# A change to a kernel

A Trainium2 kernel in raw Bass. Each change is traced through the code before it is run; then its result is given, and at the end why.

## The inputs

From the reference program:

~~~python
kernel_name = 'mk_perceiver_d1_seqx_r2_f9faf3'
~~~

The reference program's inputs, by name, type and shape:

~~~text
x: float32 [16, 64, 512]
ctx_1024: float32 [16, 512, 512]
L0_xattn_Wq: float32 [512, 1024]
L0_xattn_bq: float32 [1024]
L0_xattn_Wk: float32 [512, 1024]
L0_xattn_bk: float32 [1024]
L0_xattn_Wv: float32 [512, 1024]
L0_xattn_bv: float32 [1024]
L0_xattn_Wo: float32 [1024, 512]
L0_xattn_bo: float32 [512]
L0_xattn_ln_gamma: float32 [512]
L0_xattn_ln_beta: float32 [512]
L0_attn_Wq: float32 [512, 512]
L0_attn_bq: float32 [512]
L0_attn_Wk: float32 [512, 512]
L0_attn_bk: float32 [512]
L0_attn_Wv: float32 [512, 512]
L0_attn_bv: float32 [512]
L0_attn_Wo: float32 [512, 512]
L0_attn_bo: float32 [512]
L0_ffn_W1: float32 [8, 512, 2048]
L0_ffn_b1: float32 [8, 2048]
L0_ffn_W2: float32 [8, 2048, 512]
L0_ffn_b2: float32 [8, 512]
L0_ffn_Wr: float32 [512, 8]
L0_ffn_br: float32 [8]
~~~

## The kernel

This version passes the check below. Parts that the changes do not touch are left out, as marked.

~~~python
from contextlib import ExitStack
import numpy as np
import concourse.bass as bass
from concourse import mybir
F32 = mybir.dt.float32
F32R = mybir.dt.float32r
BF16 = mybir.dt.bfloat16
U32 = mybir.dt.uint32
I32 = mybir.dt.int32
ALU = mybir.AluOpType
ACT = mybir.ActivationFunctionType
AX = mybir.AxisListType.X
KB = 1024
P = 128
def perceiver_block(nc, a, out):
    B, TB, D = 16, 64, 512
    T = B * TB
    NT = T // P
    KD = D // P
# ... lines 20 to 24 left out
    H2, HD2 = 16, 32
    E, HID = 8, 2048
    NI = HID // P
    EPS = 1e-5
    SCALE1 = HD1 ** -0.5
    SCALE2 = HD2 ** -0.5
    with ExitStack() as stack:
        base = -(-nc.sbuf_base // 64) * 64
        def place(name, kb, shape, dt=F32):
            return nc.alloc_sbuf_tensor_at(name, shape, dt, offset=base + int(kb * KB))
        psum = stack.enter_context(nc.psum_tensor("psum", [P, 8, 512], F32))
        bank = [psum[:, i, :] for i in range(8)]
        small_at = [0]
        def small(name, shape, dt=F32):
            kb = small_at[0]
            n = int(np.prod(shape[1:])) * (2 if dt == BF16 else 4)
            small_at[0] += -(-n // 32) / 32
            assert small_at[0] <= 3
            return place(name, kb, shape, dt)
# ... lines 44 to 50 left out
        rstd = small("rstd", [P, NT])
        nmr = small("nmr", [P, NT])
        bst = small("bst", [P, 4, 6])
        mv2 = small("mv2", [P, 4, 2])
# ... lines 55 to 61 stand in the diff
        maskc = small("maskc", [P, NT, E], BF16)
        c0 = 3
# ... lines 64 to 80 left out
        x1 = place("x1", c0 + 32, [P, NT, D])
# ... lines 82 to 87 left out
        nxall = place("nxall", c0, [P, 2 * KD, T], F32R)
        Wa = [[place(f"Wa{w}{i}", o + 16 + 16 * w + 8 * i, [P, KD, D], F32R) for i in range(2)] for w in range(4)]
        s0 = c0 + 48
        absb = [place(f"absb{w}", s0 + 2 * w, [P, D]) for w in range(4)]
        cosb = place("cosb", s0 + 8, [P, D])
        sinb = place("sinb", s0 + 10, [P, D])
        nx2 = place("nx2", s0 + 12, [P, D])
        wrp = place("wrp", s0 + 14, [P, KD, P])
        r0 = s0 + 16
        x2c = place("x2c", s0 + 20, [P, KD, P])
# ... lines 98 to 111 stand in the diff
        SLOTS = E * T
        table = nc.dram_tensor("route_table", (2 * SLOTS, 2), U32).ap()
        x2n_dram = nc.dram_tensor("x2n_rows", (T + CH * P, D), F32).ap()
        before = place("before", r0, [P, P], BF16)
# ... lines 116 to 138 left out
        def sem(name):
            return stack.enter_context(nc.semaphore(name))
        def split_pairs(lhs, rhs):
            return [p for (lh, ll), (rh, rl) in zip(lhs, rhs) for p in ((lh, rh), (lh, rl), (ll, rh))]
        def pair(x, *idx):
            return (x[0][idx], x[1][idx])
        def wide(v):
            return v.unsqueeze(2).to_broadcast([P, 8, TB])
# ... lines 147 to 150 left out
        w12 = a["W12"]
        L_WQ, L_CTX0, L_WV, L_WK, L_CTX, L_WO, L_WA, L_E = 0, 4, 6, 10, 14, 44, 48, 56
# ... lines 153 to 156 left out
        def w_load(q, i):
            return L_E + q * NI + i
# ... lines 159 to 171 left out
        pT_psum, pT_done, o_psum, o_done = (sem(n) for n in ("pT_psum", "pT_done", "o_psum", "o_done"))
        c_vectors_in = sem("c_vectors_in")
        xr_loaded = [sem(f"xr_loaded{r}") for r in range(2)]
        oT_hi, oT_lo, c_res, c_bias, c_beta = (sem(n) for n in ("oT_hi", "oT_lo", "c_res", "c_bias", "c_beta"))
# ... lines 176 to 189 stand in the diff
        spares_in, e_in, count_psum, count_done = sem("spares_in"), sem("e_in"), sem("count_psum"), sem("count_done")
        listed = [sem(f"listed{e_}") for e_ in range(E)]
        gathered = sem("gathered")
        xgT_psum, xgT_hi, xgT_lo = sem("xgT_psum"), sem("xgT_hi"), sem("xgT_lo")
# ... lines 194 to 202 left out
        def d_on(i, k):
            return 0 <= i - k < NT
        def ahead(i):
            return range(4 * (i - NT), 4 * (i - NT) + 4) if NT <= i < NT + 2 else ()
        def sync_program(sp):
            def fetch(n, src):
                r = raw_of[n]
                dst = raw[r][:] if len(src.shape) == 2 else raw[r][:].rearrange("p (a b) -> p a b", a=src.shape[1])
                if raw_turn[n]:
                    sp.wait_ge(split_done[r], raw_turn[n])
                sp.dma_start(dst, src).then_inc(raw_loaded[r], 16)
# ... lines 214 to 245 left out
            for t in range(NT):
                w, c = divmod(t, 2)
                src = a[("aWq", "aWk", "aWv", "aWo")[w]].rearrange("(k p) n -> p k n", p=P)
                fetch(L_WA + t, src[:, 2 * c:2 * c + 2, :])
                if t == 1:
# ... lines 251 to 254 left out
                    sp.dma_start(brb[:], a["br"].partition_broadcast(P)).then_inc(r_in, 16)
                    sp.wait_ge(router_zero, 1)
                    sp.dma_start(wrp[:, :, 0:E], a["Wr"].rearrange("(k p) e -> p k e", p=P)).then_inc(r_in, 16)
                if t + 1 < NT:
# ... lines 259 to 297 stand in the diff
                    sp.wait_ge(out_seeded, SEEDS)
                fetch(w_load(0, i), w12[0, i])
# ... lines 300 to 308 left out
        def store_seed(sp, t):
            sp.wait_ge(acc_done, t + 1)
            sp.dma_start(out[t * P:(t + 1) * P, :], x1[:, t, :]).then_inc(out_seeded, 16)
            if t < CH:
                sp.dma_start(out[T + t * P:T + (t + 1) * P, :], x1[:, t, :]).then_inc(out_seeded, 16)
        SEEDS = 16 * (NT + CH)
        def tensor_program(pe):
            def products(dst, pairs):
                for n, (l, r) in enumerate(pairs):
                    mm = pe.matmul(dst, l, r, start=n == 0, stop=n == len(pairs) - 1)
                return mm
            def transposes(dst, srcs):
                for n, s in enumerate(srcs):
                    mm = pe.transpose(dst[:, n * P:(n + 1) * P], s, ident[:])
                return mm
            def loaded(*loads):
                for n in loads:
                    pe.wait_ge(split_done[raw_of[n]], raw_turn[n] + 1)
# ... lines 327 to 413 left out
            def c_product(t):
# ... lines 415 to 420 left out
                products(bank[r], split_pairs([pair(oT[r], slice(None), j) for j in range(NJ)],
                                              [pair(Wo, slice(None), j) for j in range(NJ)])).then_inc(c_psum, 1)
            def c_normal(t):
                pe.wait_ge(nx_done, t + 1)
# ... lines 425 to 495 stand in the diff
                if t:
                    pe.wait_ge(acc_done, t)
                transposes(bank[7], [nx2[:, k * P:(k + 1) * P] for k in range(KD)]).then_inc(x2T_psum, 1)
            def logits(t):
                if t == 0:
                    pe.wait_ge(r_in, 32)
                pe.wait_ge(x2T_done, t + 1)
                products(bank[7][:, 0:P], [(x2c[:, k, :], wrp[:, k, :]) for k in range(KD)]).then_inc(lg_psum, 1)
            def seed_turn(t):
                pe.wait_ge(route_step, 9 * t + 9)
                pe.wait_ge(slot_step, 7 * t + 1)
                if t == NT - 1:
                    pe.wait_ge(count_done, 2)
                pe.transpose(bank[7][0:E, 0:P], entry_w[:, t, :, 1], ident[:]).then_inc(wT_psum, 1)
            def rank(t):
                if t == 0:
                    pe.wait_ge(e_in, 96)
                pe.wait_ge(route_step, 9 * t + 5)
                pe.wait_ge(seen, t + 1)
                pe.matmul(bank[7][:, 256:256 + E], before[:], maskb[:, t, :], start=True, stop=False)
                pe.matmul(bank[7][:, 256:256 + E], ones[:], maskc[:, t, :], start=False, stop=True).then_inc(rank_psum, 1)
# ... lines 517 to 530 stand in the diff
                    if t:
                        pe.wait_ge(p2T_done, 2 * (t - 1) + w + 1)
                    elif w == 0:
# ... lines 534 to 579 stand in the diff
            mm.then_inc(count_psum, 1)
            seed_turn(NT - 1)
            seed(NT - 1)
# ... lines 583 to 590 left out
            def up(q, i, width):
# ... lines 592 to 595 left out
                if n >= 3:
# ... lines 597 to 603 stand in the diff
                                     [(rows[0][:, k], rows[1][:, k]) for k in range(KD)])).then_inc(h_psum, 1)
            def down(q, i, width):
# ... lines 606 to 608 left out
                if i == 0 and q:
# ... lines 610 to 616 stand in the diff
                                       start=i == 0 and m == 0, stop=i == NI - 1 and m == 2)
                mm.then_inc(y_psum, 1)
# ... lines 619 to 643 left out
        def vector_program(v):
# ... lines 645 to 743 left out
            def shift(ring, pow_done, n, done):
                m, r = mv2[:, ring, :], rstd2[:, ring, :]
                v.wait_ge(pow_done, n + 1)
                v.scalar_tensor_tensor(r[:, 1:2], m[:, 0:1], -1.0, r[:, 0:1], ALU.mult, ALU.mult).then_inc(done, 1)
            def c_scale(t):
# ... lines 749 to 756 left out
                row_stats(x1[:, t, :], 2 + r, x1_stat, t, (x1_done, t + 1))
            def nxT_low(t):
# ... lines 759 to 764 stand in the diff
                    v.wait_ge(d_vectors_in, 96)
# ... lines 766 to 780 stand in the diff
                    oT_low(t + 1)
                if 0 <= t - 2 < NT:
# ... lines 783 to 790 stand in the diff
                    v.wait_ge(c_bias, t + 1)
# ... lines 792 to 814 stand in the diff
                v.wait_ge(lg_psum, t + 1)
                if t:
                    v.wait_ge(route_step, first)
# ... lines 818 to 836 left out
            def take_rank(t):
                v.wait_ge(rank_psum, t + 1)
                if t:
                    v.wait_ge(slot_step, 7 * t)
                v.tensor_copy(rank_i[:], bank[7][:, 256:256 + E]).then_inc(slot_step, 1)
            def list_rows(t):
# ... lines 843 to 856 left out
                v.tensor_tensor(slot[:, t, :], slot_f[:], spare[:, t, :], ALU.add).then_inc(slot_step, 1)
            def take_seed(t):
# ... lines 859 to 917 stand in the diff
            v.tensor_reduce(count[:, E:E + 1], bank[7][:, 272:272 + E], AX, ALU.max).then_inc(count_done, 1)
            list_rows(NT - 1)
            take_seed(NT - 1)
            def rows_low(q, c):
                src = bank[7].rearrange("p (k z) -> p k z", k=KD)
                hi, lo = (x[:, :, c * P:(c + 1) * P] for x in xgT[q % 2])
# ... lines 924 to 928 left out
            def job(q, width, more):
                for i in range(NI + LAG + 1):
                    n = NI * q + i
                    if i < NI:
                        hi, lo = (x[:, 0:width] for x in hs[n % 3])
# ... lines 934 to 966 left out
        def scalar_program(s):
# ... lines 968 to 1093 left out
                    residual(t + 1)
            def slot_left(i):
# ... lines 1096 to 1117 stand in the diff
                    s.wait_ge(lg_psum, NT)
                    s.wait_ge(x2T_psum, NT)
                    s.wait_ge(x2n_stored, 16 * NT)
                    s.wait_ge(rope_done, 2 * NT)
                    s.wait_ge(qkT_psum, 2 * NT)
            def split_ahead(i, part):
# ... lines 1124 to 1202 stand in the diff
                if c == 0 and q >= 2:
                    s.wait_ge(h_psum, NI * (q - 1))
                elif c == 0:
# ... lines 1206 to 1267 left out
        def gpsimd_program(g):
# ... lines 1269 to 1273 left out
            def power(x, done, ready, n):
                g.wait_ge(ready, n)
                g.tensor_tensor(x, x, mhalf[:, 0:x.shape[1]], ALU.pow).then_inc(done, 1)
# ... lines 1277 to 1304 left out
            for t in range(NT + 2):
                if t < NT:
                    w, c = divmod(t, 2)
# ... lines 1308 to 1321 stand in the diff
                    power(rstd2[:, t % 2, 0:1], ya_pow, ya_stat, 3 * t + 3)
            def list_rows(t, experts):
# ... lines 1324 to 1329 left out
            def split_ahead(i, part):
# ... lines 1331 to 1362 stand in the diff
                            table[T * e_:T * (e_ + 1), :].rearrange("(p c) two -> p (c two)", p=P)).then_inc(listed[e_], 16)
# ... lines 1364 to 1405 left out
            with g.If(rows_of[E] > WIDE):
# ... lines 1407 to 1415 stand in the diff
        block.vector(vector_program)
        block.scalar(scalar_program)
        block.gpsimd(gpsimd_program)
def rope_tables():
# ... lines 1420 to 1424 left out
    sin = np.zeros((128, hd), np.float32)
# ... lines 1426 to 1448 left out
def kernel(**inputs):
# ... lines 1450 to 1452 left out
    E, D, HID = g["L0_ffn_W1"].shape
    cols = lambda v: np.ascontiguousarray(v.reshape(-1, 128).T)
    cos, sin = rope_tables()
# ... lines 1456 to 1473 left out
    rows = g["x"].shape[0] * g["x"].shape[1]
# ... lines 1475 to 1478 left out
~~~

## The check

Each version is built for the chip and then run in the instruction-level simulator with its race detector on. The run must end, and the outputs must be finite and agree with the reference within bounds. A version can fail by a data race, a semaphore race, a deadlock, NaN or inf, wrong values, a read of memory that it has not written, or a refusal by the build. The simulator fills memory that was never written with NaN and refuses most reads of bytes that still belong to an earlier tile. The race detector takes semaphore waits and drains, with what follows from them, as order. Queue order serves between TensorE's matmuls and transposes, except in the row-tile case below; on another engine it does not order a compute instruction's write after an earlier compute instruction's read, whatever the distance. It also counts as data races, when nothing orders them, two engines on one PSUM bank and 32-partition quadrant, reads included; two matmuls from different row tiles of one tiling mode into one bank and quadrant; and two Pool instructions in which different Q7 cores both read or both write the same 16 partitions, the cores being counted from each operand's start partition. A wait on an engine's compute instruction covers its earlier compute instructions. Most reads of SBUF or PSUM bytes last written under another tensor's name are refused, padding included.

## Change 1, to the kernel above

~~~diff
--- before.py
+++ after.py
@@ -55,7 +55,7 @@
         rstd2 = small("rstd2", [P, 4, 2])
         mhalf = small("mhalf", [P, 2])
         smn, ssum, srec = (small(n, [P, 3]) for n in ("smn", "ssum", "srec"))
-        mx2, sm2, rc2 = (small(n, [P, 2, 8]) for n in ("mx2", "sm2", "rc2"))
+        mx2, nm2, sm2, rc2 = (small(n, [P, 2, 8]) for n in ("mx2", "nm2", "sm2", "rc2"))
         brb = small("brb", [P, E])
         rt = small("rt", [P, 6, E])
         maskb = small("maskb", [P, NT, E], BF16)
@@ -98,14 +98,11 @@
         qk = [place(f"qk{w}", s0 + 22 + 2 * w, [P, D]) for w in range(2)]
         rtmp = [place(f"rtmp{w}", s0 + 26 + 2 * w, [P, D]) for w in range(2)]
         vn = [place(f"vn{r}", s0 + 30 + 2 * r, [P, D]) for r in range(2)]
-        kT2 = [place(f"kT2{r}", s0 + 34 + 2 * r, [P, KD, P]) for r in range(2)]
+        qT2 = place("qT2", s0 + 34, [P, KD, P])
+        kT2 = place("kT2", s0 + 36, [P, KD, P])
         P2 = [place(f"P2{r}", s0 + 38 + 2 * r, [P, 8, TB]) for r in range(2)]
         PT2 = [place(f"PT2{r}", s0 + 42 + 2 * r, [P, D]) for r in range(2)]
-        s1 = o
-        qbd2 = [place(f"qbd2{r}", s1 + 8 * r, [P, 2, 8, P]) for r in range(2)]
         s2 = o + 80
-        Vbd = [place(f"Vbd{r}", s2 + 4 * r, [P, 2, 4, P]) for r in range(2)]
-        o2f = place("o2f", s2 + 8, [P, 4, P])
         o2 = [place(f"o2{i}", s2 + 10 + 2 * i, [P, 4, P], F32R) for i in range(2)]
         NARROW, MIDDLE, WIDE = 256, 384, 512
         CH = WIDE // P
@@ -176,14 +173,13 @@
         c_psum, c_sum, ya_stat, ya_pow, c_norm = (sem(n) for n in ("c_psum", "c_sum", "ya_stat", "ya_pow", "c_norm"))
         x1_done, x1_stat, x1_pow, x1_shift = (sem(n) for n in ("x1_done", "x1_stat", "x1_pow", "x1_shift"))
         nx_done, nxT_psum, nxT_hi, nxT_lo = (sem(n) for n in ("nx_done", "nxT_psum", "nxT_hi", "nxT_lo"))
-        d_vectors_in, r_in, router_zero, d_zero = (sem(n) for n in ("d_vectors_in", "r_in", "router_zero", "d_zero"))
+        d_vectors_in, r_in, router_zero = (sem(n) for n in ("d_vectors_in", "r_in", "router_zero"))
         qkv_psum, qk_done, rope_sin, rope_cos, rope_done = (sem(n) for n in ("qkv_psum", "qk_done", "rope_sin", "rope_cos", "rope_done"))
         v2_done = sem("v2_done")
-        vbd_loaded = [sem(f"vbd_loaded{r}") for r in range(2)]
-        qkT_psum, qbd2_done, kT2_done = sem("qkT_psum"), sem("qbd2_done"), sem("kT2_done")
-        s2_psum, s2_max, s2_shift, s2_exp, s2_sum, p2_done = (sem(n) for n in ("s2_psum", "s2_max", "s2_shift", "s2_exp", "s2_sum", "p2_done"))
-        p2T_psum, p2T_done, o2_psum, o2_copy, o2_hi, o2_lo = (sem(n) for n in ("p2T_psum", "p2T_done", "o2_psum", "o2_copy", "o2_hi", "o2_lo"))
-        x1_bias, d_psum, x2_done, x2_stat, x2_pow, x2_shift = (sem(n) for n in ("x1_bias", "d_psum", "x2_done", "x2_stat", "x2_pow", "x2_shift"))
+        qkT_psum, qT2_done, kT2_done = sem("qkT_psum"), sem("qT2_done"), sem("kT2_done")
+        s2_psum, s2_max, s2_exp, s2_recip, p2_done = (sem(n) for n in ("s2_psum", "s2_max", "s2_exp", "s2_recip", "p2_done"))
+        p2T_psum, p2T_done, o2_psum, o2_hi, o2_lo = (sem(n) for n in ("p2T_psum", "p2T_done", "o2_psum", "o2_hi", "o2_lo"))
+        x1_bias, d_psum, x2_done, x2_stat, x2_pow = (sem(n) for n in ("x1_bias", "d_psum", "x2_done", "x2_stat", "x2_pow"))
         e_norm, x2n_stored, x2T_psum, x2T_done, lg_psum = (sem(n) for n in ("e_norm", "x2n_stored", "x2T_psum", "x2T_done", "lg_psum"))
         route_step, route_exp, seen, rank_psum, slot_step = (sem(n) for n in ("route_step", "route_exp", "seen", "rank_psum", "slot_step"))
         wT_psum, wT_done, seed_psum, acc_done, out_seeded = (sem(n) for n in ("wT_psum", "wT_done", "seed_psum", "acc_done", "out_seeded"))
@@ -259,39 +255,24 @@
                     residual(t + 1)
             for i in range(3):
                 fetch(w_load(0, i), w12[0, i])
-            for i in range(NT + 3):
+            for i in range(NT + 2):
                 if i == 1:
                     sp.wait_ge(x1_done, NT)
                     sp.wait_ge(c_psum, NT)
                     sp.wait_ge(nxT_psum, NT)
                     for dst, name in ((b2s, "b2"), (before, "before"), (ones, "ones"), (entry, "entry"), (slot_base, "slot_base"), (spare, "spare")):
                         sp.dma_start(dst[:], a[name]).then_inc(e_in, 16)
-                if i == NT + 1:
-                    sp.wait_ge(e_norm, NT)
-                    sp.dma_start(x2n_dram[(NT - 1) * P:NT * P, :], nx2[:]).then_inc(x2n_stored, 16)
+                if d_on(i, 3):
+                    store_seed(sp, i - 3)
                 for n in ahead(i)[0:2]:
                     fetch(w_load(0, n + 3), w12[0, n + 3])
-                if d_on(i, 0):
-                    t, r = i, i % 2
-                    sp.wait_ge(v2_done, t + 1)
-                    sp.wait_ge(d_zero, 4)
-                    if t >= 2:
-                        sp.wait_ge(o2_psum, 2 * (t - 2) + 2)
-                    for b2 in range(2):
-                        for j2 in range(2):
-                            sp.dma_start(Vbd[r][64 * j2:64 * j2 + 64, b2, :, 64 * j2:64 * j2 + 64],
-                                         vn[r][64 * b2:64 * b2 + 64, :].rearrange("p (j z) -> p j z", j=4)[:, :, 64 * j2:64 * j2 + 64]
-                                         ).then_inc(vbd_loaded[r], 16)
-                for n in ahead(i)[2:3]:
-                    fetch(w_load(0, n + 3), w12[0, n + 3])
-                if d_on(i, 3) and i - 3 < NT - 1:
-                    store_seed(sp, i - 3)
-                if d_on(i, 2) and i < NT + 1:
+                if d_on(i, 2):
                     t = i - 2
                     sp.wait_ge(e_norm, t + 1)
                     sp.dma_start(x2n_dram[t * P:(t + 1) * P, :], nx2[:]).then_inc(x2n_stored, 16)
-                for n in ahead(i)[3:4]:
+                for n in ahead(i)[2:4]:
                     fetch(w_load(0, n + 3), w12[0, n + 3])
+            store_seed(sp, NT - 2)
             store_seed(sp, NT - 1)
             for i in range(11, NI):
                 if i == 13:
@@ -425,71 +406,55 @@
                 if t >= 2:
                     pe.wait_ge(nxT_lo, t - 1)
                 transposes(bank[2 + t % 2], [nxc[:, k * P:(k + 1) * P] for k in range(KD)]).then_inc(nxT_psum, 1)
-            def score_pairs(t, b2):
-                r = t % 2
-                return [(bank[5 + b2][:, j * TB:(j + 1) * TB], qbd2[r][:, b2, j, :], kT2[r][:, j // 2, b2 * TB:(b2 + 1) * TB])
-                        for j in range(8)]
-            def d_products(w, t, ts):
-                big, narrow = [], []
-                if t is not None:
-                    rows = slice(t * P, (t + 1) * P)
-                    big = split_pairs([(nxall[:, k, rows], nxall[:, KD + k, rows]) for k in range(KD)],
-                                      [pair(Wa[w], slice(None), k) for k in range(KD)])
-                    pe.wait_ge(nxT_lo, t + 1)
-                    if t == 0:
-                        loaded(L_WA + 2 * w, L_WA + 2 * w + 1)
-                    if w == 0 and t == 0:
-                        pe.wait_ge(c_sum, NT - 1)
-                    elif w == 0 and t == 1:
-                        pe.wait_ge(qk_done, 1)
-                    elif w == 0:
-                        pe.wait_ge(qk_done, 2 * (t - 1) + 1)
-                        if t >= 3:
-                            pe.wait_ge(x2_done, t - 2)
-                    elif w == 1 and t == 0:
-                        pe.wait_ge(c_sum, NT)
-                    elif w == 1:
-                        pe.wait_ge(qk_done, 2 * (t - 1) + 2)
-                        if t >= 2:
-                            pe.wait_ge(o2_copy, 4 * (t - 1))
-                    elif t == 0:
+            def project(t, w):
+                rows = slice(t * P, (t + 1) * P)
+                pe.wait_ge(nxT_lo, t + 1)
+                if t == 0:
+                    loaded(L_WA + 2 * w, L_WA + 2 * w + 1)
+                    if w < 2:
+                        pe.wait_ge(c_sum, NT - 1 + w)
+                    else:
                         pe.wait_ge(nxT_lo, NT - 1)
-                    else:
-                        pe.wait_ge(v2_done, t)
-                        if t >= 2:
-                            pe.wait_ge(o2_copy, 4 * (t - 1))
-                if ts is not None:
-                    narrow = score_pairs(ts, w)
-                    pe.wait_ge(qbd2_done, 4 * ts + 4)
-                    pe.wait_ge(kT2_done, ts + 1)
-                    if ts:
-                        pe.wait_ge(s2_shift, 2 * (ts - 1) + w + 1)
-                for n in range(max(len(big), len(narrow))):
-                    if n < len(big):
-                        mm = pe.matmul(bank[w], *big[n], start=n == 0, stop=n == len(big) - 1)
-                        if n == len(big) - 1:
-                            mm.then_inc(qkv_psum, 1)
-                    if n < len(narrow):
-                        mm = pe.matmul(*narrow[n], start=True, stop=True)
-                        if n == len(narrow) - 1:
-                            mm.then_inc(s2_psum, 1)
+                elif w == 0:
+                    pe.wait_ge(qk_done, 2 * t - 1)
+                    if t >= 2:
+                        pe.wait_ge(o2_lo, t - 1)
+                elif w == 1:
+                    pe.wait_ge(qk_done, 2 * t)
+                    if t >= 2:
+                        pe.wait_ge(x2_done, t - 1)
+                else:
+                    pe.wait_ge(v2_done, t)
+                products(bank[w], split_pairs([(nxall[:, k, rows], nxall[:, KD + k, rows]) for k in range(KD)],
+                                              [pair(Wa[w], slice(None), k) for k in range(KD)])).then_inc(qkv_psum, 1)
+            def d_scores(t):
+                pe.wait_ge(qT2_done, t + 1)
+                pe.wait_ge(kT2_done, t + 1)
+                for pair_of in range(2):
+                    if t:
+                        pe.wait_ge(s2_exp, 2 * (t - 1) + pair_of + 1)
+                for g in range(4):
+                    for b2 in range(2):
+                        at = (2 * g + b2) * TB
+                        cols = slice(b2 * TB, (b2 + 1) * TB)
+                        for h in (0, 2, 1, 3):
+                            rows = slice(32 * h, 32 * h + 32)
+                            mm = pe.matmul(bank[5 + h // 2][64 * (h % 2):64 * (h % 2) + 64, at:at + TB], qT2[rows, g, cols], kT2[rows, g, cols],
+                                           start=True, stop=True)
+                            if g == 3 and b2 == 1 and h in (1, 3):
+                                mm.then_inc(s2_psum, 1)
             for t in range(NT + 2):
                 if t < NT:
                     c_product(t)
                 else:
-                    d_products(t - NT, 0, None)
+                    project(0, t - NT)
                 if 0 <= t - 2 < NT:
                     c_normal(t - 2)
-            d_products(2, 0, None)
             def d_out(t):
                 pe.wait_ge(o2_lo, t + 1)
                 if t == 0:
                     loaded(L_WA + 6, L_WA + 7)
-                if t + 2 < NT:
-                    pe.wait_ge(qk_done, 2 * (t + 2) + 1)
-                if t:
-                    pe.wait_ge(x2_done, t)
-                products(bank[0], split_pairs([pair(o2, slice(None), g) for g in range(4)],
+                products(bank[1], split_pairs([pair(o2, slice(None), g) for g in range(4)],
                                               [pair(Wa[3], slice(None), g) for g in range(4)])).then_inc(d_psum, 1)
             def turn_x2(t):
                 pe.wait_ge(e_norm, t + 1)
@@ -517,14 +482,14 @@
             def seed(t):
                 pe.wait_ge(wT_done, t + 1)
                 pe.matmul(bank[7], wT[:], b2s[:], start=True, stop=True).then_inc(seed_psum, 1)
-            def turn_p(t, b2):
-                flat = P2[b2][:].rearrange("p j k -> p (j k)")
-                pe.wait_ge(p2_done, 2 * t + b2 + 1)
-                if b2 == 0:
-                    pe.wait_ge(qbd2_done, 4 * t + 4)
+            def turn_p(t, pair_of):
+                flat = P2[pair_of][:].rearrange("p j k -> p (j k)")
+                pe.wait_ge(p2_done, 2 * t + pair_of + 1)
+                if pair_of == 0:
+                    pe.wait_ge(qT2_done, t + 1)
                 else:
                     pe.wait_ge(kT2_done, t + 1)
-                transposes(bank[3 + b2], [flat[:, g * P:(g + 1) * P] for g in range(4)]).then_inc(p2T_psum, 1)
+                transposes(bank[3 + pair_of], [flat[:, g * P:(g + 1) * P] for g in range(4)]).then_inc(p2T_psum, 1)
             def d_turn(t):
                 for w in range(2):
                     pe.wait_ge(rope_done, 2 * t + w + 1)
@@ -534,46 +499,48 @@
                         pe.wait_ge(nxT_lo, NT)
                     transposes(bank[3 + w], [qk[w][:, g * P:(g + 1) * P] for g in range(4)]).then_inc(qkT_psum, 1)
             def d_weigh(t):
-                r = t % 2
-                for b2 in range(2):
-                    pe.wait_ge(p2T_done, 2 * t + b2 + 1)
-                    if b2 == 0:
-                        pe.wait_ge(vbd_loaded[r], 64 * (t // 2 + 1))
-                    if t + 1 < NT:
-                        if b2 == 0:
-                            pe.wait_ge(qk_done, 2 * (t + 1) + 2)
-                        else:
-                            pe.wait_ge(v2_done, t + 2)
-                    elif b2 == 0:
-                        pe.wait_ge(o2_copy, 4 * t)
-                    for g in range(4):
-                        mm = pe.matmul(bank[1 + b2][:, g * P:(g + 1) * P], Vbd[r][:, b2, g, :], PT2[b2][:, g * P:(g + 1) * P], start=True, stop=True)
-                    mm.then_inc(o2_psum, 1)
-            for i in range(NT + 3):
-                t, ts = (i if d_on(i, 0) else None), (i - 1 if d_on(i, 1) else None)
-                if i == NT + 1:
-                    d_out(NT - 1)
-                for w in range(3):
-                    if (d_on(i, 0) and i > 0) or (d_on(i, 1) and w < 2):
-                        d_products(w, t, ts if w < 2 else None)
-                    if d_on(i, 3) and w == 0:
-                        turn_x2(i - 3)
-                    if d_on(i, 3) and w == 1:
-                        logits(i - 3)
-                if d_on(i, 2) and i < NT + 1:
-                    d_out(i - 2)
+                pe.wait_ge(p2T_done, 2 * t + 2)
+                pe.wait_ge(v2_done, t + 1)
+                if t + 1 < NT:
+                    pe.wait_ge(qk_done, 2 * (t + 1) + 2)
+                else:
+                    pe.wait_ge(x2_done, t)
+                for g in range(4):
+                    for h in range(4):
+                        for b2 in range(2):
+                            keys = slice(64 * b2, 64 * b2 + 64)
+                            at = g * P + 64 * (h % 2)
+                            mm = pe.matmul(bank[b2][32 * h:32 * h + 32, g * TB:(g + 1) * TB], vn[t % 2][keys, g * P + 32 * h:g * P + 32 * h + 32],
+                                           PT2[h // 2][keys, at:at + TB], start=True, stop=True)
+                mm.then_inc(o2_psum, 1)
+            for i in range(NT + 2):
+                if 0 < i < NT:
+                    project(i, 0)
+                if d_on(i, 3):
+                    seed(i - 3)
+                if 0 < i < NT:
+                    project(i, 1)
                 if d_on(i, 1):
                     turn_p(i - 1, 0)
                     turn_p(i - 1, 1)
-                if d_on(i, 3) and i - 3 < NT - 1:
-                    rank(i - 3)
-                    seed_turn(i - 3)
+                if d_on(i, 2):
+                    turn_x2(i - 2)
+                if d_on(i, 0):
+                    project(i, 2)
+                if d_on(i, 1):
+                    d_weigh(i - 1)
+                if d_on(i, 2):
+                    logits(i - 2)
                 if d_on(i, 0):
                     d_turn(i)
                 if d_on(i, 1):
-                    d_weigh(i - 1)
-                if d_on(i, 3) and i - 3 < NT - 1:
-                    seed(i - 3)
+                    d_out(i - 1)
+                if d_on(i, 0):
+                    d_scores(i)
+                if d_on(i, 2) and i - 2 < NT - 1:
+                    rank(i - 2)
+                    seed_turn(i - 2)
+            seed(NT - 2)
             rank(NT - 1)
             for n, m in enumerate((maskb, maskc)):
                 mm = pe.matmul(bank[7][:, 272:272 + E], ones[:], m[:, NT - 1, :], start=n == 0, stop=n == 1)
@@ -597,7 +564,7 @@
                     pe.wait_ge(gelu_done, n - 2)
                 elif n == 0:
                     pe.wait_ge(x2_done, NT)
-                    pe.wait_ge(o2_copy, 4 * NT)
+                    pe.wait_ge(o2_lo, NT)
                 rows = [x[:, :, 0:width] for x in xgT[q % 2]]
                 products(bank[n % 3][:, 0:width],
                          split_pairs([(Wh[i][0][:, k * P:(k + 1) * P], Wh[i][1][:, k * P:(k + 1) * P]) for k in range(KD)],
@@ -610,7 +577,7 @@
                     pe.wait_ge(y_done, CH * q)
                 elif i == 0:
                     pe.wait_ge(p2T_done, 2 * NT)
-                    pe.wait_ge(s2_shift, 2 * NT)
+                    pe.wait_ge(s2_exp, 2 * NT)
                 for c in range(width // P):
                     for m, (x, y) in enumerate(((0, 0), (0, 1), (1, 0))):
                         mm = pe.matmul(bank[3 + c], hr[x][:, c * P:(c + 1) * P], Wh[i][y][:, 512:1024],
@@ -759,6 +726,8 @@
                 src, rows = bank[2 + t % 2].rearrange("p (k q) -> p k q", k=KD), slice(t * P, (t + 1) * P)
                 v.wait_ge(nxT_hi, t + 1)
                 v.tensor_tensor(nxall[:, KD:2 * KD, rows], src, nxall[:, 0:KD, rows], ALU.subtract).then_inc(nxT_lo, 1)
+            def turning(x):
+                return x.rearrange("p (h d) -> p h d", d=HD2)[:, :, 10:30]
             def d_bias(t, w):
                 v.wait_ge(qkv_psum, 3 * t + w + 1)
                 if t == 0 and w == 0:
@@ -766,15 +735,19 @@
                 if t:
                     v.wait_ge(qkT_psum, 2 * (t - 1) + w + 1)
                 v.tensor_tensor(qk[w][:], bank[w], absb[w][:], ALU.add).then_inc(qk_done, 1)
-                xe, te, se = (z.rearrange("p (c two) -> p c two", two=2) for z in (qk[w][:], rtmp[w][:], sinb[:]))
-                v.wait_ge(qk_done, 2 * t + w + 1)
+            def d_rope(t, w):
+                q, x, sin = turning(qk[w][:]), turning(rtmp[w][:]), turning(sinb[:])
+                xe, te, se = (z.rearrange("p h (c two) -> p h c two", two=2) for z in (q, x, sin))
+                n = 2 * t + w
+                v.wait_ge(qk_done, n + 1)
                 if t:
-                    v.wait_ge(rope_done, 2 * (t - 1) + w + 1)
-                v.tensor_tensor(te[:, :, 0], xe[:, :, 1], se[:, :, 0], ALU.mult).then_inc(rope_sin, 1)
-                v.tensor_tensor(te[:, :, 1], xe[:, :, 0], se[:, :, 1], ALU.mult).then_inc(rope_sin, 1)
-            def d_rope(t, w):
-                v.wait_ge(rope_cos, 2 * t + w + 1)
-                v.tensor_tensor(qk[w][:], qk[w][:], rtmp[w][:], ALU.add).then_inc(rope_done, 1)
+                    v.wait_ge(rope_done, n - 1)
+                v.tensor_tensor(te[:, :, :, 0], xe[:, :, :, 1], se[:, :, :, 0], ALU.mult).then_inc(rope_sin, 1)
+                v.tensor_tensor(te[:, :, :, 1], xe[:, :, :, 0], se[:, :, :, 1], ALU.mult).then_inc(rope_sin, 1)
+                v.wait_ge(rope_sin, 2 * n + 2)
+                v.tensor_tensor(q, q, turning(cosb[:]), ALU.mult).then_inc(rope_cos, 1)
+                v.wait_ge(rope_cos, n + 1)
+                v.tensor_tensor(q, q, x, ALU.add).then_inc(rope_done, 1)
             oT_low(0)
             for t in range(NT + 2):
                 if t + 1 < NT:
@@ -783,8 +756,6 @@
                     shift(2 + t % 2, x1_pow, t - 2, x1_shift)
                 if 0 <= t - 1 < NT:
                     c_scale(t - 1)
-                if t == NT + 1:
-                    d_bias(0, 0)
                 if 0 <= t - 2 < NT:
                     nxT_low(t - 2)
                 if t < NT:
@@ -792,23 +763,20 @@
                     v.wait_ge(c_psum, t + 1)
                     v.tensor_tensor(ya[t % 2][:], bank[t % 2], ya[t % 2][:], ALU.add).then_inc(c_sum, 1)
                     row_stats(ya[t % 2][:], t % 2, ya_stat, t, (c_sum, t + 1))
-            def softmax_a(t, b2):
-                sv = bank[5 + b2].rearrange("p (j k) -> p j k", j=8)
-                n = 2 * t + b2
+            def d_max(t, pair_of):
+                n = 2 * t + pair_of
                 v.wait_ge(s2_psum, n + 1)
-                v.tensor_reduce(mx2[:, b2, :], sv, AX, ALU.max).then_inc(s2_max, 1)
-                v.wait_ge(s2_max, n + 1)
                 if t:
-                    v.wait_ge(p2T_psum, n - 1)
-                v.tensor_tensor(P2[b2][:], sv, wide(mx2[:, b2, :]), ALU.subtract).then_inc(s2_shift, 1)
-            def softmax_b(t, b2):
-                n = 2 * t + b2
+                    v.wait_ge(s2_exp, n - 1)
+                v.tensor_reduce(mx2[:, pair_of, :], bank[5 + pair_of].rearrange("p (j k) -> p j k", j=8), AX, ALU.max).then_inc(s2_max, 1)
+                v.wait_ge(s2_max, 2 * n + 1)
+                v.tensor_scalar(nm2[:, pair_of, :], mx2[:, pair_of, :], -SCALE2, None, ALU.mult).then_inc(s2_max, 1)
+            def d_share(t, pair_of):
+                n = 2 * t + pair_of
                 v.wait_ge(s2_exp, n + 1)
-                v.tensor_reduce(sm2[:, b2, :], P2[b2][:], AX, ALU.add).then_inc(s2_sum, 1)
-                v.wait_ge(s2_sum, 2 * n + 1)
-                v.reciprocal(rc2[:, b2, :], sm2[:, b2, :]).then_inc(s2_sum, 1)
-                v.wait_ge(s2_sum, 2 * n + 2)
-                v.tensor_tensor(P2[b2][:], P2[b2][:], wide(rc2[:, b2, :]), ALU.mult).then_inc(p2_done, 1)
+                v.reciprocal(rc2[:, pair_of, :], sm2[:, pair_of, :]).then_inc(s2_recip, 1)
+                v.wait_ge(s2_recip, n + 1)
+                v.tensor_tensor(P2[pair_of][:], P2[pair_of][:], wide(rc2[:, pair_of, :]), ALU.mult).then_inc(p2_done, 1)
             def route(t):
                 lg, top, ex, mk, sm, ng = (rt[:, i, :] for i in range(6))
                 first = 9 * t
@@ -859,59 +827,72 @@
                 v.wait_ge(seed_psum, t + 1)
                 v.tensor_tensor(x1[:, t, :], bank[7], x1[:, t, :], ALU.add).then_inc(acc_done, 1)
             def d_out(t):
+                ring = t % 2
                 v.wait_ge(d_psum, t + 1)
                 v.wait_ge(x1_bias, t + 1)
-                v.tensor_tensor(x1[:, t, :], bank[0], x1[:, t, :], ALU.add).then_inc(x2_done, 1)
+                v.tensor_tensor(x1[:, t, :], bank[1], x1[:, t, :], ALU.add).then_inc(x2_done, 1)
                 if t >= 2:
                     v.wait_ge(e_norm, t - 1)
-                row_stats(x1[:, t, :], t % 2, x2_stat, t, (x2_done, t + 1))
+                v.wait_ge(x2_done, t + 1)
+                v.bn_stats(bst[:, ring, :], x1[:, t, :]).then_inc(x2_stat, 1)
+                v.wait_ge(x2_stat, 3 * t + 1)
+                v.bn_aggr(mv2[:, ring, :], bst[:, ring, :]).then_inc(x2_stat, 1)
+                v.wait_ge(x2_stat, 3 * t + 2)
+                v.tensor_scalar(rstd2[:, ring, 0:1], mv2[:, ring, 1:2], EPS, None, ALU.add).then_inc(x2_stat, 1)
+            def norm_x2(t):
+                ring = t % 2
+                v.wait_ge(x2_pow, t + 1)
+                if t:
+                    v.wait_ge(x2T_psum, t)
+                    v.wait_ge(x2n_stored, 16 * t)
+                v.tensor_scalar(nx2[:], x1[:, t, :], mv2[:, ring, 0:1], rstd2[:, ring, 0:1], ALU.subtract, ALU.mult).then_inc(e_norm, 1)
+            def o2_low(t):
+                both = psum[:, 0:2, 0:4 * TB].rearrange("p b (g q) -> p g b q", g=4)
+                hi, lo = (x[:].rearrange("p g (b q) -> p g b q", b=2) for x in o2)
+                v.wait_ge(o2_hi, t + 1)
+                v.tensor_tensor(lo, both, hi, ALU.subtract).then_inc(o2_lo, 1)
             def split_ahead(i, part):
                 for n in ahead(i)[part]:
                     if lo_on_vector(0, n):
                         split_lo(w_load(0, n), Wh[n][1][:], Wh[n][0][:])
-            for i in range(NT + 3):
-                if i == NT + 1:
-                    d_out(NT - 1)
-                    shift((NT - 1) % 2, x2_pow, NT - 1, x2_shift)
-                if d_on(i, 0) and i > 0:
+            for i in range(NT + 2):
+                if d_on(i, 2):
+                    d_out(i - 2)
+                if d_on(i, 1):
+                    d_share(i - 1, 0)
+                if d_on(i, 0):
                     d_bias(i, 0)
                 if d_on(i, 1):
-                    softmax_a(i - 1, 0)
+                    d_share(i - 1, 1)
+                if d_on(i, 2):
+                    norm_x2(i - 2)
                 if d_on(i, 0):
                     d_rope(i, 0)
-                split_ahead(i, slice(0, 1))
-                if d_on(i, 1):
-                    softmax_b(i - 1, 0)
+                if d_on(i, 3):
+                    take_seed(i - 3)
                 if d_on(i, 0):
                     d_bias(i, 1)
-                if d_on(i, 1):
-                    softmax_a(i - 1, 1)
-                if d_on(i, 3):
-                    route(i - 3)
-                if d_on(i, 0):
                     d_rope(i, 1)
-                split_ahead(i, slice(1, 2))
-                if d_on(i, 1):
-                    softmax_b(i - 1, 1)
+                split_ahead(i, slice(0, 1))
                 if d_on(i, 0):
                     v.wait_ge(qkv_psum, 3 * i + 3)
                     if i >= 2:
-                        v.wait_ge(vbd_loaded[i % 2], 64 * (i // 2))
+                        v.wait_ge(o2_psum, i - 1)
                     v.tensor_tensor(vn[i % 2][:], bank[2], absb[2][:], ALU.add).then_inc(v2_done, 1)
-                if d_on(i, 2) and i < NT + 1:
-                    d_out(i - 2)
-                if d_on(i, 3) and i - 3 < NT - 1:
-                    take_rank(i - 3)
+                if d_on(i, 1):
+                    o2_low(i - 1)
+                split_ahead(i, slice(1, 2))
+                if d_on(i, 2):
+                    route(i - 2)
                 split_ahead(i, slice(2, 3))
-                if d_on(i, 1):
-                    v.wait_ge(o2_hi, i)
-                    v.tensor_tensor(o2[1][:], o2f[:], o2[0][:], ALU.subtract).then_inc(o2_lo, 1)
-                if d_on(i, 3) and i - 3 < NT - 1:
-                    list_rows(i - 3)
-                    take_seed(i - 3)
-                if d_on(i, 2) and i < NT + 1:
-                    shift((i - 2) % 2, x2_pow, i - 2, x2_shift)
+                if d_on(i, 0):
+                    d_max(i, 0)
+                    d_max(i, 1)
+                if d_on(i, 2) and i - 2 < NT - 1:
+                    take_rank(i - 2)
+                    list_rows(i - 2)
                 split_ahead(i, slice(3, 4))
+            take_seed(NT - 2)
             v.wait_ge(count_psum, 1)
             take_rank(NT - 1)
             v.tensor_copy(count[:, 0:E], bank[7][:, 272:272 + E]).then_inc(count_done, 1)
@@ -1096,22 +1077,21 @@
                 if i < 6:
                     s.wait_ge(qkv_psum, 3 * (NT - 1) + i // 2 + 1)
                 elif i < 8:
-                    s.wait_ge(s2_psum, 2 * NT)
+                    s.wait_ge(c_psum, NT)
                 elif i == 8:
                     s.wait_ge(x1_bias, NT)
-                    s.wait_ge(rope_done, 2 * NT)
-                    s.wait_ge(vbd_loaded[1], 64 * (NT // 2))
+                    s.wait_ge(v2_done, NT)
                 elif i == 9:
                     s.wait_ge(rope_done, 2 * NT)
-                    s.wait_ge(vbd_loaded[1], 64 * (NT // 2))
                     s.wait_ge(s2_psum, 2 * NT)
+                    s.wait_ge(o2_psum, NT)
                 elif i == 10:
-                    s.wait_ge(p2T_psum, 2 * NT)
-                    s.wait_ge(o2_psum, 2 * NT)
+                    s.wait_ge(s2_psum, 2 * NT)
+                    s.wait_ge(o2_psum, NT)
                 elif i < 13:
                     s.wait_ge(d_psum, NT)
                 elif i == 15:
-                    s.wait_ge(o2_psum, 2 * NT)
+                    s.wait_ge(o2_psum, NT)
                     s.wait_ge(seed_psum, NT)
                     s.wait_ge(out_seeded, SEEDS)
                 else:
@@ -1124,79 +1104,62 @@
                 for n in ahead(i)[part]:
                     slot_left(n)
                     split_high(w_load(0, n), Wh[n][0][:])
-            def norm_x2(t):
-                ring = t % 2
-                s.wait_ge(x2_shift, t + 1)
+            def d_exp(t, pair_of):
+                n = 2 * t + pair_of
+                s.wait_ge(s2_max, 2 * n + 2)
                 if t:
-                    s.wait_ge(x2T_psum, t)
-                    s.wait_ge(x2n_stored, 16 * t)
-                s.activation(nx2[:], x1[:, t, :], ACT.Identity, bias=rstd2[:, ring, 1:2], scale=rstd2[:, ring, 0:1]).then_inc(e_norm, 1)
-            def turned_p(t, b2):
-                s.wait_ge(p2T_psum, 2 * t + b2 + 1)
+                    s.wait_ge(p2T_psum, n - 1)
+                    s.wait_ge(s2_recip, n - 1)
+                for j in range(8):
+                    act = s.activation(P2[pair_of][:, j, :], bank[5 + pair_of][:, j * TB:(j + 1) * TB], ACT.Exp, bias=nm2[:, pair_of, j:j + 1],
+                                       scale=SCALE2, accum_out=sm2[:, pair_of, j:j + 1])
+                act.then_inc(s2_exp, 1)
+            def turned_p(t, pair_of):
+                s.wait_ge(p2T_psum, 2 * t + pair_of + 1)
                 if t:
-                    s.wait_ge(o2_psum, 2 * (t - 1) + b2 + 1)
-                s.activation(PT2[b2][:], bank[3 + b2], ACT.Copy).then_inc(p2T_done, 1)
+                    s.wait_ge(o2_psum, t)
+                s.activation(PT2[pair_of][:], bank[3 + pair_of], ACT.Copy).then_inc(p2T_done, 1)
             def turned_seed(t):
                 s.wait_ge(wT_psum, t + 1)
                 if t:
                     s.wait_ge(seed_psum, t)
                 s.activation(wT[:], bank[7][0:E, 0:P], ACT.Copy).then_inc(wT_done, 1)
-            for i in range(NT + 3):
+            for i in range(NT + 2):
                 if d_on(i, 3):
-                    t = i - 3
+                    turned_seed(i - 3)
+                if d_on(i, 1):
+                    d_exp(i - 1, 0)
+                    d_exp(i - 1, 1)
+                split_ahead(i, slice(0, 1))
+                if d_on(i, 1):
+                    turned_p(i - 1, 0)
+                    turned_p(i - 1, 1)
+                if d_on(i, 2):
+                    t = i - 2
                     s.wait_ge(x2T_psum, t + 1)
                     if t:
                         s.wait_ge(lg_psum, t)
                     s.activation(x2c[:], bank[7].rearrange("p (k q) -> p k q", k=KD), ACT.Copy).then_inc(x2T_done, 1)
-                if i == NT + 1:
-                    norm_x2(NT - 1)
-                if d_on(i, 1):
-                    s.wait_ge(s2_shift, 2 * (i - 1) + 1)
-                    s.activation(P2[0][:], P2[0][:], ACT.Exp, scale=SCALE2).then_inc(s2_exp, 1)
-                split_ahead(i, slice(0, 1))
-                if d_on(i, 1):
-                    s.wait_ge(s2_shift, 2 * (i - 1) + 2)
-                    s.activation(P2[1][:], P2[1][:], ACT.Exp, scale=SCALE2).then_inc(s2_exp, 1)
-                if d_on(i, 3):
-                    s.wait_ge(route_step, 9 * (i - 3) + 3)
-                    s.activation(rt[:, 2, :], rt[:, 0, :], ACT.Exp, bias=rt[:, 5, 0:1]).then_inc(route_exp, 1)
-                split_ahead(i, slice(1, 2))
-                if d_on(i, 1):
-                    turned_p(i - 1, 0)
-                    turned_p(i - 1, 1)
-                if d_on(i, 3) and i - 3 < NT - 1:
-                    turned_seed(i - 3)
-                if d_on(i, 0):
-                    t, r = i, i % 2
-                    s.wait_ge(qkT_psum, 2 * t + 1)
-                    if t == 0:
-                        s.wait_ge(d_zero, 4)
-                    if t >= 2:
-                        s.wait_ge(s2_psum, 2 * (t - 2) + 2)
-                    src = bank[3].rearrange("p (g b q) -> p b g q", g=4, b=2)
-                    for h in range(4):
-                        rows = slice(32 * h, 32 * h + 32)
-                        dst = qbd2[r][rows, :, h // 2:8:2, 64 * (h % 2):64 * (h % 2) + 64]
-                        s.activation(dst, src[rows], ACT.Copy).then_inc(qbd2_done, 1)
-                    s.wait_ge(qkT_psum, 2 * t + 2)
-                    s.activation(kT2[r][:], bank[4].rearrange("p (g q) -> p g q", g=4), ACT.Copy).then_inc(kT2_done, 1)
-                split_ahead(i, slice(2, 3))
                 if d_on(i, 1):
                     t = i - 1
-                    both = psum[:, 1:3, :].rearrange("p b (g h q) -> p b g h q", g=4, h=2)
-                    s.wait_ge(o2_psum, 2 * t + 2)
-                    if t:
-                        s.wait_ge(o2_lo, t)
-                    for h in range(4):
-                        rows = slice(32 * h, 32 * h + 32)
-                        s.activation(o2f[rows, :, :].rearrange("p g (b q) -> p b g q", b=2), both[rows, :, :, h % 2, :], ACT.Copy).then_inc(o2_copy, 1)
-                    s.wait_ge(o2_copy, 4 * t + 4)
+                    s.wait_ge(o2_psum, t + 1)
                     if t:
                         s.wait_ge(d_psum, t)
-                    s.activation(o2[0][:], o2f[:], ACT.Copy).then_inc(o2_hi, 1)
-                if d_on(i, 2) and i < NT + 1:
-                    norm_x2(i - 2)
-                split_ahead(i, slice(3, 4))
+                    s.activation(o2[0][:].rearrange("p g (b q) -> p g b q", b=2), psum[:, 0:2, 0:4 * TB].rearrange("p b (g q) -> p g b q", g=4),
+                                 ACT.Copy).then_inc(o2_hi, 1)
+                split_ahead(i, slice(1, 2))
+                if d_on(i, 0):
+                    s.wait_ge(qkT_psum, 2 * i + 1)
+                    if i:
+                        s.wait_ge(s2_psum, 2 * i)
+                    s.activation(qT2[:], bank[3].rearrange("p (g q) -> p g q", g=4), ACT.Copy).then_inc(qT2_done, 1)
+                    s.wait_ge(qkT_psum, 2 * i + 2)
+                    s.activation(kT2[:], bank[4].rearrange("p (g q) -> p g q", g=4), ACT.Copy).then_inc(kT2_done, 1)
+                if d_on(i, 2):
+                    s.wait_ge(route_step, 9 * (i - 2) + 3)
+                    s.activation(rt[:, 2, :], rt[:, 0, :], ACT.Exp, bias=rt[:, 5, 0:1]).then_inc(route_exp, 1)
+                split_ahead(i, slice(2, 4))
+            turned_seed(NT - 2)
             tab_w = tab[:].bitcast(F32)
             def rows_high(q, c):
                 src = bank[7].rearrange("p (k z) -> p k z", k=KD)
@@ -1308,14 +1271,8 @@
                     split_lo(L_WA + t, Wa[w][1][:, 2 * c:2 * c + 2, :], Wa[w][0][:, 2 * c:2 * c + 2, :])
                 if t == 1:
                     g.memset(wrp[:], 0.0).then_inc(router_zero, 1)
-                if t == NT:
-                    g.wait_ge(c_psum, NT)
-                    for x in qbd2:
-                        g.memset(x[:], 0.0).then_inc(d_zero, 1)
                 if 0 <= t - 1 < NT:
                     power(rstd2[:, 2 + (t - 1) % 2, 0:1], x1_pow, x1_stat, 3 * (t - 1) + 3)
-                if t == NT + 1:
-                    rope(g, 0, 0)
                 if t + 1 < NT:
                     residual(t + 1)
                 if t < NT:
@@ -1331,32 +1288,21 @@
                 for n in ahead(i)[part]:
                     if not lo_on_vector(0, n):
                         split_lo(w_load(0, n), Wh[n][1][:], Wh[n][0][:])
-            for i in range(NT + 3):
-                if i == NT + 1:
-                    power(rstd2[:, (NT - 1) % 2, 0:1], x2_pow, x2_stat, 3 * NT)
-                if d_on(i, 0) and i > 0:
-                    rope(g, i, 0)
-                if d_on(i, 4):
-                    list_rows(i - 4, range(0, 3))
-                split_ahead(i, slice(0, 1))
-                if d_on(i, 0):
-                    rope(g, i, 1)
-                if i == 0:
+            for i in range(NT + 2):
+                if i == 1:
                     g.wait_ge(x1_done, NT)
-                    for x in Vbd:
-                        g.memset(x[:], 0.0).then_inc(d_zero, 1)
-                if i == 1:
                     g.memset(maskc[:, 0, :], 0.0).then_inc(seen, 1)
-                split_ahead(i, slice(1, 2))
+                if d_on(i, 2):
+                    power(rstd2[:, (i - 2) % 2, 0:1], x2_pow, x2_stat, 3 * (i - 2) + 3)
+                if d_on(i, 3):
+                    list_rows(i - 3, range(0, E))
                 if d_on(i, 0):
                     if i == 0:
                         g.wait_ge(nxT_lo, NT)
+                        g.wait_ge(d_vectors_in, 96)
                     g.tensor_tensor(x1[:, i, :], x1[:, i, :], absb[3][:], ALU.add).then_inc(x1_bias, 1)
-                if d_on(i, 2) and i < NT + 1:
-                    power(rstd2[:, (i - 2) % 2, 0:1], x2_pow, x2_stat, 3 * (i - 2) + 3)
-                if d_on(i, 4):
-                    list_rows(i - 4, range(3, E))
-                split_ahead(i, slice(2, 4))
+                split_ahead(i, slice(0, 4))
+            list_rows(NT - 2, range(0, E))
             def get_list(e_):
                 g.wait_ge(listed[e_], LISTED)
                 g.dma_start(tab[:, e_, :, :].rearrange("p c two -> p (c two)"),
@@ -1407,9 +1353,6 @@
                 gather(E)
                 for q in range(E, 2 * E):
                     job(q, WIDE, q + 1 < 2 * E)
-        def rope(g, t, w):
-            g.wait_ge(rope_sin, 4 * t + 2 * w + 2)
-            g.tensor_tensor(qk[w][:], qk[w][:], cosb[:], ALU.mult).then_inc(rope_cos, 1)
         block = stack.enter_context(nc.Block())
         block.sync(sync_program)
         block.tensor(tensor_program)
~~~

### Trace

1. The hunks, in order.
- Small tiles: adds `nm2`, 64 bytes.
- Placement: `qT2` at s0+34 and `kT2` at s0+36 replace the `kT2` ring; `qbd2`, `Vbd` and `o2f` go.
- Semaphores: `d_zero`, `vbd_loaded`, `qbd2_done`, `s2_shift`, `s2_sum`, `o2_copy` and `x2_shift` go; `qT2_done` and `s2_recip` come.
- SP: the loop shrinks from NT+3 to NT+2 trips, the `Vbd` DMAs go, and `store_seed(sp, NT - 2)` is added after it.
- PE: `project`, `d_scores` (banks 5, 6), `d_weigh` (banks 0, 1), `d_out` (bank 1), a new trip order, and `seed(NT - 2)` after the loop.
- `up`/`down`: waits renamed.
- DVE: the whole rope, `d_max`, `d_share`, `norm_x2`, `o2_low`, a new order, and `take_seed(NT - 2)` after the loop.
- ACT: `slot_left` waits, `d_exp` with accumulator outputs, `qT2`/`kT2` copies, and `turned_seed(NT - 2)` after the loop.
- Pool: memsets and rope go, `list_rows` is lag 3, and `list_rows(NT - 2, ...)` follows the loop.

2. Row tiles in `d_scores`. Does a bank quadrant receive two row tiles? h=0 reads rows 0-31 and writes bank 5, partitions 0-63. h=1 reads rows 32-63 and writes bank 5, partitions 64-127. h=2 and h=3 do the same in bank 6 with rows 64-95 and 96-127. Each quadrant sees one row tile. The increments sit on h=1 and then h=3 of the last group; the Trainium skill's TensorE page says matmuls complete in order, so `s2_psum` 2t+1 covers bank 5.

3. `d_weigh`. Keys 64*b2 go to bank b2, partitions 32h, so row tiles 0 and 64 use different banks. P2 column j=2g+b2 turns into partitions 64*b2+k and columns 64*(h%2)+q. `PT2[h // 2][keys, at:at + TB]` picks exactly those. Output [32, 64] lands at dimension 32h, column g*64+q, and `o2` reads it as "p g b q". The layout agrees.

4. Banks 0 and 1 over trips. At t=2 `project(2,0)` waits for `qk_done` 3 and `o2_lo` 1; `project(2,1)` waits for `qk_done` 4 and `x2_done` 1. `d_weigh(1)` waits for `qk_done` 6, and the last one for `x2_done` 7. `d_out(t)` waits for `o2_lo` t+1. Every reader of the two banks is covered.

5. Softmax. `d_max` counts `s2_max` 2n+1 and 2n+2, and `d_exp` waits for 2n+2. `nm2` is rewritten only after `s2_exp` n-1. `sm2` is protected by `s2_recip` n-1, and P2 by `p2T_psum` n-1. `rc2`: `s2_exp` n+1 follows `p2T_psum` n-1, which follows the previous multiply's `p2_done`. Closed.

6. Rope. For n=2t+w, `rope_sin` reaches 2n+2, then cos, then the add, each waited for. `rtmp[w]` is reused after `rope_done` n-1. The slice 10:30 depends on the tables of `rope_tables`, whose deciding lines are left out. `norm_x2` waits for `x2_pow`, `x2T_psum` and `x2n_stored`; `mv2` is guarded by `e_norm` t-1.

7. Trip order of a middle trip, i=4. DVE `d_out(2)` feeds Pool `power(2)`, then `norm_x2(2)`, then PE `turn_x2(2)`, which also waits for `acc_done` 2, from `take_seed(1)` in the same DVE trip, fed by PE `seed(1)` earlier in that PE trip. `route(2)` needs ACT's exp, placed after the `qT2` copy, which needs `d_turn(4)`, which needs `rope_done` already issued on DVE. No cycle.

8. The loop ends. With T=1024 and P=128, NT=8. `range(NT + 2)` gives i=0..9. `d_on(i, 3)` is `0 <= i - 3 < 8`, so at i=9 it holds with i-3=6, which is NT-2. Inside the loop trip 9 therefore runs:
- SP `store_seed(sp, i - 3)` for 6;
- PE `seed(6)`;
- DVE `take_seed(6)`;
- ACT `turned_seed(6)`;
- Pool `list_rows(6, range(0, E))`.
After the loop each engine runs the NT-2 call again. Is the in-loop call limited by another condition? The lines read `if d_on(i, 3): seed(i - 3)` and `if d_on(i, 3): take_seed(i - 3)`, with no further bound. Tile 6 is processed twice.

9. What the second PE call meets. PE trip 9 issues `seed(6)` (its `wT_done` 7 is met, since `seed_turn(6)` ran in trip 8), then `turn_x2(7)`, then `logits(7)`, which writes bank 7 columns 0:P and makes `lg_psum` 8. `d_on(9, 0)` and `d_on(9, 1)` are false, and rank is excluded by `i - 2 < NT - 1`. Next comes `seed(NT - 2)`: `pe.wait_ge(wT_done, t + 1)` asks for 7 again, already passed. The matmul `pe.matmul(bank[7], wT[:], b2s[:], ...)` starts at once over the whole bank.

10. The reader on the other side. DVE `route(7)` begins with `v.wait_ge(lg_psum, t + 1)`, that is 8, to take the logits from bank 7. Its reading line is left out, but the wait and the former guard `route_step` before bank 7 is reused in `rank` and `seed_turn` show the use. Nothing between the second seed and route's read orders them, as the PE waits for no `route_step` there. That is a PE write against a DVE access of one bank and quadrant.

11. Other effects of the repetition, all on printed lines. ACT's second `turned_seed(6)` waits for `wT_psum` 7 and `seed_psum` 6, both already met, and writes `wT` while the PE's second seed reads it; neither waits for the other. It also reads bank 7 unordered with that seed's write. SP's second `store_seed(6)` waits for `acc_done` 7, met by the first `take_seed(6)`, and reads `x1[:, 6, :]` while DVE's second `take_seed(6)` writes it. That second call also adds the seed to `x1` again. `out_seeded` receives one increment of 16 more than `SEEDS`, so the wait for SEEDS can be met with a store still in flight.

12. Remaining places. `slot_left` 6 and 7 wait for `c_psum` NT, the same condition the removed memset of `qbd2` at o had. Slots 8 to 10 wait between them for `x1_bias`, `v2_done`, `rope_done`, `s2_psum` and `o2_psum`, which cover `absb`, `rtmp[1]`, `vn`, `qT2`, `kT2`, P2 and PT2[0]. `down` uses `s2_exp` 2*NT for banks 5 and 6. These close.

13. Weighing. The attention rewrite is consistent. The duplicated NT-2 tail is certain on every schedule: it leaves unordered accesses to bank 7, `wT` and `x1`. Wrong values (a seed added twice, logits overwritten) and a loose `out_seeded` count follow from the same lines, but the race detector meets the unordered bank 7 and `wT` accesses first. The forecast is a data race.

Verdict before the run: it fails with a data race (chance of passing: 4 in 100).

### Result

The version failed with a data race.

~~~text
PsumBankConflict: PSUM bank conflict (core 0): DVE READ(psum) and the earlier PE WRITE(psum) both use PSUM bank 7, partitions 0-31, and nothing orders them: the earlier instruction is PE instruction #6045 and engine DVE is only synchronized with PE instructions through #6044.
Prior Instruction I-8417 :  PE Matmult wait:S[wT_done]>=7 out=[dt.float32@psum_set+3584:[[4096, 128], [1, 512]]] in=[dt.float32@b2s_166_set:[[512, 8], [1, 512]], dt.float32@wT_51_set:[[128, 8], [1, 128]]] start_tensor_calc=True stop_tensor_calc=True tile_size=(32, 128) tile_position=(0, 0)  update:S[seed_psum]++1
Current Instruction I-24338 : DVE TensorTensor wait:S[route_step]>=63 out=[dt.float32@rt_70_set:[[48, 128], [1, 8]]] in=[dt.float32@psum_set+3584:[[4096, 128], [1, 8]], dt.float32@brb_69_set:[[8, 128], [1, 8]]] op=AluOpType.add  update:S[route_step]++1
~~~

## Trying a fix

Steps 8 to 10 found this. PE #6045, waiting `wT_done` 7, is the post-loop `seed(NT - 2)`; DVE, waiting `route_step` 63, is `route(7)`. Since `turn_x2(7)` needs `acc_done` 7, tile 6 belongs inside trip 9, so the five tail calls must go.

~~~diff
--- before.py
+++ after.py
@@ -273,5 +273,4 @@
                 for n in ahead(i)[2:4]:
                     fetch(w_load(0, n + 3), w12[0, n + 3])
-            store_seed(sp, NT - 2)
             store_seed(sp, NT - 1)
             for i in range(11, NI):
@@ -541,5 +540,4 @@
                     rank(i - 2)
                     seed_turn(i - 2)
-            seed(NT - 2)
             rank(NT - 1)
             for n, m in enumerate((maskb, maskc)):
@@ -893,5 +891,4 @@
                     list_rows(i - 2)
                 split_ahead(i, slice(3, 4))
-            take_seed(NT - 2)
             v.wait_ge(count_psum, 1)
             take_rank(NT - 1)
@@ -1160,5 +1157,4 @@
                     s.activation(rt[:, 2, :], rt[:, 0, :], ACT.Exp, bias=rt[:, 5, 0:1]).then_inc(route_exp, 1)
                 split_ahead(i, slice(2, 4))
-            turned_seed(NT - 2)
             tab_w = tab[:].bitcast(F32)
             def rows_high(q, c):
@@ -1303,5 +1299,4 @@
                     g.tensor_tensor(x1[:, i, :], x1[:, i, :], absb[3][:], ALU.add).then_inc(x1_bias, 1)
                 split_ahead(i, slice(0, 4))
-            list_rows(NT - 2, range(0, E))
             def get_list(e_):
                 g.wait_ge(listed[e_], LISTED)
~~~

Each engine now handles tile 6 once, in trip 9, before `turn_x2(7)` passes `acc_done` 7. The `seed_psum`, `acc_done`, `listed` and `out_seeded` counts return to one step per tile, and no seed write follows `logits(7)`. No new wait is added, and the remaining calls still bring each of these counts to what is waited for, so no new deadlock is expected. What remains is a fault hidden later in the run, such as a weight slot freed too early, or wrong values from the 10:30 rope slice. Chance of passing: 85 in 100.

The patched version passed the check.

The pass bears out that the repeated tail calls were the fault. The message names only the second `seed(NT - 2)`; no smaller subset of the five removals ran alone, and the patched version was not run on a chip. The patch cures the repeat and keeps the rewrite. The forecast's "no seed write follows `logits(7)`" is false: `seed(NT - 1)` does, ordered by `seed_turn`'s wait. Nor does every engine finish tile 6 before `turn_x2(7)` passes `acc_done` 7: SP's `store_seed(6)` itself waits for that count. `out_seeded` takes two increments of 16 per tile below `CH`, and `listed`'s count rests partly on left-out lines.

## Why change 1 failed

The deciding rule, given by the check and by the Trainium skill's PSUM page, is that two engines on one bank and quadrant need an order.

Before the change no NT-2 call stood after the loop. The next bank 7 write after `logits(7)` was `rank(NT - 1)`, which waits for `route_step` 9*t+5 and so for the read of the logits.

On a chip the matmul could collide with the read, or overwrite the logits first; the skill's page describes both a hardware error and wrong data. A second `take_seed(6)` would also add the seed to `x1` twice (not run).

The trace in hindsight. The cause was reached before the run; steps 8 to 10 decided it.

Recounted: the `out_seeded` total is 208 against SEEDS of 192, one increment of 16 more.

Step 10 rested on a left-out reading line, and the message now shows that DVE read. Step 6 left the 10:30 slice open because of left-out tables; the patched version keeps the slice and passes the value check.

The further effects in step 11 on `wT`, `x1` and `out_seeded` were not shown by any run. The patched version has none of them, because their repeated calls are removed.

To carry over. When a software-pipelined loop's trip count or stage lag changes, or calls are added after it, evaluate the stage condition at the last trip, and check that no stage of a tile runs both inside and after the loop. Different stages of one tile may be split between the two, as tile 7's are here.
